# A change to a kernel

A Trainium2 kernel in raw Bass. Each change is traced through the code before it is run; then its result is given, and at the end why.

## The inputs

From the reference program:

~~~python
kernel_name = 'mk_conv_preact_d2_conv_nchw512_33f758'
_drawn_inputs = setup_inputs
def setup_inputs(seed: int = 0):
    np.random.seed(seed)
    _w = jnp.asarray
    def _rec_inputs():
        import jax
        import jax.numpy as jnp
        _gk = jax.random.key(seed)
        x = -0.000125 + 0.9999 * jax.random.normal(jax.random.fold_in(_gk, 1), (16, 512, 64, 64), jnp.float32)
        return x
    x = _rec_inputs()
    def _L0_conv_setup():
        import jax, jax.numpy as jnp
        import numpy as np
        KERNEL_SIZE = 5
        EPS = 1e-06
        def spatial_descriptor(x, k):
            b, c, h, w = x.shape
            p = k // 2
            xp = jnp.pad(x, ((0, 0), (0, 0), (p, p), (p, p)))
            corrs = [jnp.sum(x * jax.lax.dynamic_slice(xp, (0, 0, di, dj), (b, c, h, w)), axis=1) for di in range(k) for dj in range(k)]
            return jnp.stack(corrs, axis=1)
        key = jax.random.key(seed)
        k1, k2 = jax.random.split(key)
        b, c, h, w = (16, 512, 64, 64)
        hidden = 512
        input_dim = c + KERNEL_SIZE * KERNEL_SIZE
        x = jax.random.normal(k1, (b, c, h, w), dtype=jnp.float32)
        W = jax.random.normal(k2, (hidden, input_dim), dtype=jnp.float32) * (1.0 / np.sqrt(input_dim))
        bias = jnp.zeros((hidden,), dtype=jnp.float32)
        return {'x': x, 'W': W, 'bias': bias}
    _L0_conv_all = _L0_conv_setup()
    _L0_conv_in = {k: v for k, v in _L0_conv_all.items() if k in ('W', 'bias', )}
    del _L0_conv_all
    def _L1_conv_setup():
        import jax, jax.numpy as jnp
        import numpy as np
        KERNELS = (1, 3, 5, 7, 9, 11, 13)
        def _maxpool_same(x, k):
            if k == 1:
                return x
            return jax.lax.reduce_window(x, -jnp.inf, jax.lax.max, window_dimensions=(1, 1, k, k), window_strides=(1, 1, 1, 1), padding='SAME')
        key = jax.random.key(seed)
        k_x, k_w1, k_b1, k_w2, k_b2 = jax.random.split(key, 5)
        b, c, h, w = (8, 512, 64, 64)
        c16 = c // 16
        x = jax.random.normal(k_x, (b, c, h, w), dtype=jnp.float32)
        w1 = jax.random.normal(k_w1, (c16, c), dtype=jnp.float32) * (1.0 / np.sqrt(c))
        b1 = jax.random.normal(k_b1, (c16,), dtype=jnp.float32) * 0.1
        w2 = jax.random.normal(k_w2, (c, c16), dtype=jnp.float32) * (1.0 / np.sqrt(c16))
        b2 = jax.random.uniform(k_b2, (c,), dtype=jnp.float32, minval=0.0, maxval=6.0)
        return {'x': x, 'w1': w1, 'b1': b1, 'w2': w2, 'b2': b2}
    _L1_conv_all = _L1_conv_setup()
    _L1_conv_in = {k: v for k, v in _L1_conv_all.items() if k in ('w1', 'b1', 'w2', 'b2', )}
    del _L1_conv_all
    return {
        "x": x,
        "L0_conv_W": _L0_conv_in["W"],
        "L0_conv_bias": _L0_conv_in["bias"],
        "L1_conv_w1": _L1_conv_in["w1"],
        "L1_conv_b1": _L1_conv_in["b1"],
        "L1_conv_w2": _L1_conv_in["w2"],
        "L1_conv_b2": _L1_conv_in["b2"],
    }
def setup_inputs(seed=0):
    import zlib
    import numpy as np
    out = dict(_drawn_inputs(seed))
    spreads = {'L0_conv_bias': (0.0, 0.1)}
    factors = {'L1_conv_w1': 7.04, 'L1_conv_b1': 3.854}
    for name, (base, spread) in spreads.items():
        noise = np.random.default_rng([zlib.crc32(name.encode()), seed]).standard_normal(out[name].shape)
        drawn = base * np.exp(spread * noise) if base else spread * noise
        out[name] = jnp.asarray(drawn.astype(out[name].dtype))
    for name, factor in factors.items():
        out[name] = (out[name] * factor).astype(out[name].dtype)
    return out
~~~

## The kernel

This version passes the check below. Parts that the changes do not touch are left out, as marked.

~~~python
import numpy as np
from contextlib import ExitStack
import concourse.bass as bass
from concourse import mybir
P = 128
C, H, W = 512, 64, 64
PIX = H * W
CT = C // P
ROWS = 8
CH = H // ROWS
CW = ROWS * W
NB = H // 2
PAIRS = ROWS // 2
PRING = 2 * PAIRS
AFTER, SAME, BEFORE = range(3)
KS = 5
D = KS * KS
CG = 16
HID = 32
NCLS = 6
SC = 64.0
EPS = 1e-5
# ... lines 23 to 29 stand in the diff
REP = 3 * 32
QUADS = 4
QW = CW // QUADS
def const_arrays():
    p = np.arange(P)
    band = (np.abs(p[:, None] % W - p[None, :] % W) <= KS // 2).astype(np.float32)
    pick = np.zeros((P, 3, 2, QUADS, 32), np.float32)
    for role in range(3):
# ... lines 38 to 46 left out
    ident = np.eye(P, dtype=np.float32)
    before = (p[:, None] < p[None, :]).astype(np.float32)
# ... lines 49 to 51 left out
def turned_rows():
    rows = np.full((D * KS,), C, np.int64)
# ... lines 54 to 59 left out
def build(nc, x, wt, wturn, bias, w1t, b1, w2t, b2, consts, out):
    fp32, fp16, i32 = mybir.dt.float32, mybir.dt.float16, mybir.dt.int32
    ALU, ACT, AX = mybir.AluOpType, mybir.ActivationFunctionType, mybir.AxisListType
    B = x.shape[0]
    NC = B * CT
    NPL = NC * P
    NT = -(-(NC + NCLS - 1) // BUFS) * BUFS
    COLS = min(8, NC // 2)
    assert B >= 4 and NC % (2 * COLS) == 0
    nc.disable_value_cache = True
    x_v = x.rearrange("b (t p) h w -> b p t (h w)", p=P)
    wturn_v = wturn.rearrange("a (b n) -> (a b) n", n=C)[0:64, :].rearrange("(m q) n -> m (q n)", q=2)
# ... lines 72 to 77 stand in the diff
    with ctx:
        def sem(name):
            return ctx.enter_context(nc.semaphore(name))
        def sb(name, shape, dt):
            return ctx.enter_context(nc.sbuf_tensor(name, shape, dt))
        cst = sb("cst", [P, CONST_W], fp32)
        o = 0
        band = cst[:, o:o + P]; o += P
# ... lines 86 to 89 left out
        ident = cst[:, o:o + P]; o += P
        before = cst[:, o:o + P]; o += P
# ... lines 92 to 105 left out
        ARENA = 50944
        arena = sb("arena", [P, ARENA], fp32)
        pos = [0]
        def take(n):
            pos[0] += n
            assert pos[0] <= ARENA
            return arena[:, pos[0] - n:pos[0]]
        take(2 * CT * PIX)
        gh = take(CT * RING * CW // 2).bitcast(fp16).rearrange("p (t n) -> p t n", t=CT)
# ... lines 115 to 127 stand in the diff
        stage_w = arena[:, CT * PIX:CT * PIX + CT * C].rearrange("p (t n) -> p t n", t=CT)
        stage_d = arena[:, CT * PIX + CT * C:CT * PIX + (CT + 2) * C]
        def xs_quarter(par, q):
            return arena[:, bass.ds(par * (CT * PIX), CT * PIX)]\
# ... lines 132 to 156 left out
        tnum = v(NT)
        tcls = v(NT)
        recs = v(NC * REC).rearrange("p (n e) -> p n e", e=REC)
        assert pos[0] <= 2 * CT * PIX + CT * RING * CW
# ... lines 161 to 174 stand in the diff
        diag = v(2 * 3 * P).rearrange("p (s k n) -> p s k n", s=2, k=3)
        cls_i = v(NT).bitcast(i32)
        idx = v(BUFS).bitcast(i32)
        const_t = v(2)
        psum = ctx.enter_context(nc.psum_tensor("psum", [P, 8, 512], fp32))
        GRAM0, BANK_A, BANK_N = 4, 6, 7
# ... lines 181 to 183 left out
        x_loaded = [sem(f"x_loaded{q}") for q in range(4)]
# ... lines 185 to 196 left out
        s_after = sem("s_after")
# ... lines 198 to 205 left out
        grouped = [sem(f"grouped{h}") for h in range(2)]
        s_conv = sem("s_conv")
# ... lines 208 to 213 stand in the diff
        s_issue = sem("s_issue")
        s_carry = sem("s_carry")
# ... lines 216 to 225 left out
        s_at = sem("s_at")
        s_placed = sem("s_placed")
# ... lines 228 to 233 stand in the diff
        s_own = sem("s_own")
        s_pool = sem("s_pool")
# ... lines 236 to 244 left out
        def classed(a):
            return a.rearrange("p (k s) -> p s k", k=8)
        def by_column(a):
            return a.rearrange("p (s k) -> p s k", k=8)
# ... lines 249 to 256 left out
        def _(sp):
# ... lines 258 to 269 left out
            for q in range(4):
                sp.dma_start(xs_quarter(1, q), x_v[1, :, :, q * 1024:(q + 1) * 1024]).then_inc(x_loaded[q], 16)
            def regroup(i, c):
                n, half = i * CH + c, c % 2
                sp.wait_ge(s_th, n + 1)
                if not (isinstance(i, int) and i == 0 and c < 2):
                    sp.wait_ge(s_conv, (n - 1) * CT)
                for rep, src in ((0, fh), (1, fh), (2, fl)):
                    if rep == 2:
                        sp.wait_ge(s_t, n + 1)
                    for t in range(QUADS):
                        sp.dma_start(tpair[32 * rep:32 * rep + 32, half, t * QW:(t + 1) * QW],
                                     src[32 * t:32 * t + 32, half, :]).then_inc(grouped[half], 16)
            def store(i, q):
# ... lines 284 to 296 stand in the diff
                    if c % 2 == 0 and c:
                        store(i, c // 2 - 1)
                    if c < 2 and load_prev:
                        load(i - 1, 2 + c)
                    if c in (4, 6) and load_own:
                        load(i, c // 2 - 2)
# ... lines 303 to 308 stand in the diff
                sp.dma_start(w2_sb[0:HID, :], w2t[:, :]).then_inc(s_w12, 16)
                sp.dma_start(b1_sb[0:HID, :], b1.rearrange("(e a) -> e a", a=1)).then_inc(s_w12, 16)
                sp.dma_start(b2_sb, b2.rearrange("(t p) -> p t", p=P), allow_slow_non_contiguous=True).then_inc(s_w12, 16)
            image(0, prev=False, load_prev=False)
            with sp.Fori(1, B - 2) as i:
                image(i)
# ... lines 315 to 324 stand in the diff
                n0 = (i * CH + c) * CT
                slot = slice((c % RING) * CW, (c % RING + 1) * CW)
# ... lines 327 to 330 left out
            def image(i, last):
                for c in range(CH):
                    n = i * CH + c
                    half = c % 2
                    pool.wait_ge(s_fn, n + 1)
                    if not (isinstance(i, int) and i == 0 and c < 2):
                        pool.wait_ge(grouped[half], (i * (CH // 2) + c // 2) * GROUPED)
                    pool.sem_inc(s_issue, 1)
                    pool.tensor_copy(fh[:, half, :], fn).then_inc(s_th, 1)
                    pool.wait_ge(s_th, n + 1)
                    pool.tensor_tensor(fl[:, half, :], fn, fh[:, half, :], ALU.subtract).then_inc(s_t, 1)
                    if c + 3 < CH:
                        low_parts(i, c + 3)
                    elif not last:
                        low_parts(i + 1, c + 3 - CH)
# ... lines 346 to 351 left out
            pool.wait_ge(s_conv, B * CH * CT)
            pool.iota(plane_i.rearrange("p (n a) -> p n a", a=1), [[C, B], [P, CT]], base=0, channel_multiplier=1)\
                .then_inc(s_iota, 1)
            pool.iota(tnum_i, [[1, NT]], base=0, channel_multiplier=0).then_inc(s_iota, 1)
            pool.iota(lane_i, [[1, P]], base=0, channel_multiplier=0).then_inc(s_iota, 1)
# ... lines 357 to 362 stand in the diff
            def gather(t, b):
                pool.sem_inc(s_issue, 1)
                pool.memset(recs_in[:, b, :], 0.0)
                pool.tensor_copy(idx[:, b:b + 1], ids_i[:, bass.ds(t, 1)]).then_inc(s_idx, 1)
                pool.wait_ge(s_idx, t + 1)
                pool.sem_inc(s_issue, 1)
                with pool.If(class_of(t) < NCLS):
                    pool.indirect_dma_start(out=recs_in[:, b, :], out_offset=None, in_=rec_dram[:, :],
                                            in_offset=bass.IndirectOffsetOnAxis(ap=idx[:, b:b + 1], axis=0),
                                            bounds_check=NPL - 1, oob_is_err=False).then_inc(gathered[b], 16)
                    pool.indirect_dma_start(out=bufs[:, b, :], out_offset=None, in_=y_dram[:, :],
                                            in_offset=bass.IndirectOffsetOnAxis(ap=idx[:, b:b + 1], axis=0),
                                            bounds_check=NPL - 1, oob_is_err=False).then_inc(gathered[b], 16)
# ... lines 376 to 381 stand in the diff
                with pool.If(class_of(t) < NCLS):
                    pool.indirect_dma_start(out=out_rows[:, :],
                                            out_offset=bass.IndirectOffsetOnAxis(ap=idx[:, b:b + 1], axis=0),
                                            in_=bufs[:, b, :], in_offset=None,
                                            bounds_check=NPL - 1, oob_is_err=False).then_inc(written[b], 16)
# ... lines 387 to 392 stand in the diff
                if not (isinstance(t, int) and t + 2 >= NT):
                    gather(t + 2, (u + 2) % BUFS)
# ... lines 395 to 400 stand in the diff
            with pool.Fori(1, NT // BUFS - 1) as g:
                def turn_of(t, back):
                    return (g + (1 if back >= 0 else 0)) * 16
                for u in range(BUFS):
# ... lines 405 to 408 left out
            for b in range(BUFS):
                pool.wait_ge(written[b], NT // BUFS * 16)
        @block.scalar
        def _(act):
# ... lines 413 to 415 left out
            def normalise(i, c, first=False, between=None):
# ... lines 417 to 420 left out
                for ct in range(CT):
                    if not (isinstance(n0, int) and n0 + ct < 2):
                        act.wait_ge(s_gl, n0 + ct - 1)
                    act.sem_inc(s_carry_a, 1)
# ... lines 425 to 427 left out
                    act.activation(gh[:, ct, (c % RING) * CW:(c % RING + 1) * CW], piece, ACT.Identity,
                                   bias=gbias[:, ct:ct + 1], scale=grstd[:, ct:ct + 1]).then_inc(s_gh, 1)
                    if between and ct == 1:
                        between()
# ... lines 432 to 437 stand in the diff
                    act.wait_ge(s_added, n - 1)
                act.activation(relu[:, o % 2, :], psum[:, o, :], ACT.Relu, bias=bias_sb[:, o:o + 1],
# ... lines 440 to 448 stand in the diff
                    first = isinstance(n, int) and n == 0
                    act.wait_ge(s_pick, n + 1)
                    act.activation(sq, psum[:, BANK_A, 0:QW], ACT.Square).then_inc(s_sq, 1)
                    act.wait_ge(s_norm, n + 1)
                    act.activation(sq, psum[:, BANK_N, 0:QW], ACT.Sqrt, bias=epsd[:, :]).then_inc(s_root, 1)
                    if not first:
                        for o in range(CT):
                            conv_out(n - 1, o)
                    if c + 1 < CH:
                        turn = lambda: after(i, c + 1)
                    elif not last:
                        turn = lambda: after(i + 1, 0)
                    else:
                        turn = lambda: None
                    if c + 3 < CH:
                        normalise(i, c + 3, first=first, between=turn)
                    elif not last:
                        normalise(i + 1, c + 3 - CH, between=turn)
                    else:
                        turn()
                    if c == STATS_AT and not last:
                        group_root(i + 1)
# ... lines 471 to 480 left out
            for o in range(CT):
                conv_out(B * CH - 1, o)
            act.wait_ge(s_smm, 2)
            act.activation(sr, psum[:, 1, 0:NC], ACT.Sqrt, bias=epsg[:, :]).then_inc(s_sroot, 1)
            def pad_plane(t, u):
# ... lines 486 to 498 stand in the diff
                    act.wait_ge(s_res, (t - 1) * 8)
                for k in range(3):
                    act.activation(diag[:, s, k, :], ident, ACT.Copy, scale=recs_in[:, u, k:k + 1])
                act.activation(const_t[:, s:s + 1], recs_in[:, u, 3:4], ACT.Copy).then_inc(s_diag, 1)
# ... lines 503 to 514 left out
            def class_of(t):
                return act.value_load(cls_i[0:1, bass.ds(t, 1)], min_val=0, max_val=NCLS)
# ... lines 517 to 540 left out
        def _(dve):
            def split_conv_weights():
                dve.wait_ge(s_const, 48)
                dve.tensor_scalar(stage_w, stage_w, SC, None, ALU.mult).then_inc(s_wsplit, 1)
# ... lines 545 to 548 left out
            def split_descriptor_weights():
                dve.wait_ge(s_wd_in, 48)
                dve.tensor_scalar(stage_d[0:REP, :], stage_d[0:REP, :], SC, None, ALU.mult).then_inc(s_wsplit, 1)
                dve.wait_ge(s_wsplit, 4)
# ... lines 553 to 564 stand in the diff
                dve.wait_ge(s_vchain, b + 1)
                dve.sem_inc(s_carry, 1)
                for ct in range(CT):
                    last = dve.bn_aggr(aggx[:, ct, :], bnx[:, ct, :, :].rearrange("p c s -> p (c s)"))
                last.then_inc(s_xagg, 1)
            def group_spreads(i):
# ... lines 571 to 573 left out
                dve.tensor_copy(gm[:, :], psum[:, BANK_N, 0:CT]).then_inc(s_vchain, 1)
# ... lines 575 to 577 left out
                dve.tensor_tensor(gd[:, :], gd[:, :], gd[:, :], ALU.mult).then_inc(s_vchain, 1)
                dve.wait_ge(s_vchain, b + 4)
                dve.tensor_tensor(gd[:, :], gd[:, :], aggx[:, :, 1], ALU.add).then_inc(s_xagg, 1)
            def group_values(i):
# ... lines 582 to 585 left out
                dve.tensor_tensor(grs[:, :], gd[:, :], gd[:, :], ALU.mult).then_inc(s_vchain, 1)
                dve.wait_ge(s_vchain, b + 6)
                dve.scalar_tensor_tensor(grs[:, :], psum[:, BANK_N, CT:2 * CT], EPS, grs[:, :],
                                         ALU.add, ALU.mult).then_inc(s_vchain, 1)
                dve.wait_ge(s_vchain, b + 7)
                dve.tensor_scalar(grs[:, :], grs[:, :], -0.5 * SC, 1.5 * SC, ALU.mult, ALU.add).then_inc(s_newton, 1)
                dve.wait_ge(s_newton, 3 * i + 1)
                dve.tensor_tensor(grstd[:, :], grs[:, :], gd[:, :], ALU.mult).then_inc(s_newton, 1)
                dve.wait_ge(s_newton, 3 * i + 2)
                dve.scalar_tensor_tensor(gbias[:, :], gm[:, :], -1.0, grstd[:, :], ALU.mult, ALU.mult)\
                    .then_inc(s_newton, 1)
# ... lines 597 to 616 stand in the diff
                y = xs(o, c * CW, CW, i % 2)
                dve.wait_ge(s_relu, n + 1)
# ... lines 619 to 624 stand in the diff
                dve.reciprocal(sq, sq).then_inc(s_rinv, 1)
                dve.wait_ge(s_rinv, n + 1)
                if not (isinstance(n, int) and n == 0):
                    dve.wait_ge(s_t, n)
                dve.tensor_tensor(fn, psum[:, BANK_A, 0:QW], sq, ALU.mult).then_inc(s_fn, 1)
            def masks_of(i, c, between):
                if not (isinstance(i, int) and i == 0 and c == 0):
                    dve.wait_ge(s_pick, i * CH + c)
                for k in range(PAIRS):
# ... lines 634 to 640 stand in the diff
                    elif first:
                        res = []
                    else:
                        res = [lambda o=o: residual(i - 1, CH - 1, o) for o in range(CT)]
                    between = [[lambda: descriptor(i, c)], res[0:1], res[1:2], res[2:4]]
                    if c + 1 < CH:
                        masks_of(i, c + 1, between)
                    elif not last:
                        masks_of(i + 1, 0, between)
                    else:
                        for fs_ in between:
                            for f in fs_:
# ... lines 653 to 661 stand in the diff
                        group_spreads(i + 1)
                        group_values(i + 1)
            def keep_stats(i):
                dve.wait_ge(s_y, (i + 1) * CH * CT)
                dve.sem_inc(s_carry, 1)
# ... lines 667 to 672 left out
            def sort_planes():
# ... lines 674 to 724 left out
                for k in range(NCLS):
                    cols = slice(k * NC, (k + 1) * NC)
# ... lines 727 to 737 left out
                for k in range(NCLS):
                    cols = slice(k * NC, (k + 1) * NC)
# ... lines 740 to 747 left out
                def place(g, u):
# ... lines 749 to 751 left out
                    cols = bass.ds(g * COLS, COLS)
# ... lines 753 to 758 left out
                    dve.sem_inc(s_carry, 1)
# ... lines 760 to 764 left out
                if NC // COLS > 2:
                    with dve.Fori(1, NC // (2 * COLS)) as h:
                        for u in range(2):
                            place(h * 2 + u, u)
# ... lines 769 to 774 stand in the diff
                link(dve.scalar_tensor_tensor(ids, psum[:, 6, 0:NT], -1.0, empty, ALU.add, ALU.add))
                dve.tensor_copy(ids_i, ids).then_inc(s_sorted, 1)
            OWN = 22
            def pools(t, s, k):
                used = [0]
                def op(dst, a, b, wait=True, signal=s_own):
                    if wait and used[0]:
                        dve.wait_ge(s_own, t * OWN + used[0])
                    ins = dve.tensor_tensor(dst, a, b, ALU.max)
                    ins.then_inc(signal, 1)
# ... lines 785 to 791 stand in the diff
                        op(mid(w, 0, 30 + r), mid(m, 0, 30 + r), mid(m, 1, 30 + r))
                        core = w
                    if r == 4:
                        op(mid(m, 0, 32), mid(w, 0, 32), mid(w, 2, 32))
                        core = m
                    if r in (3, 5):
                        op(mid(w, 0, 14 + (r + 1) // 2, 1), mid(m, 1, 14 + (r + 1) // 2, 2),
                           mid(m, 2, 14 + (r + 1) // 2, 2))
                        if r == 5:
                            op(mid(w, 0, 16, 1), mid(w, 0, 16, 1), mid(w, 1, 16, 1))
                        op(mid(m, 0, 16, 2), mid(w, 0, 16, 1), mid(m, 0, 16, 2))
# ... lines 803 to 826 stand in the diff
                cls_t = dve.value_load(cls_i[0:1, bass.ds(t, 1)], min_val=0, max_val=NCLS)
                def waits():
                    dve.wait_ge(s_ypad, t + 1)
                    if not (isinstance(t, int) and t < 2):
                        dve.wait_ge(s_mix, (t - 1) * 8)
                    if not (isinstance(t, int) and t == 0):
                        dve.wait_ge(s_pool, t)
                def branch(lo, hi):
                    if lo == hi:
                        waits()
                        if lo == NCLS:
                            dve.sem_inc(s_own, OWN)
                            dve.sem_inc(s_rows, 1)
                            dve.sem_inc(s_pool, 1)
# ... lines 841 to 846 left out
                    with dve.Else():
                        branch(mid + 1, hi)
                branch(0, NCLS)
# ... lines 850 to 857 stand in the diff
                    split_descriptor_weights()
            group_sums(0)
# ... lines 860 to 879 stand in the diff
                dve.memset(small[:, s, :, 0:W + 2:W + 1], LOWEST).then_inc(s_pads, 1)
# ... lines 881 to 887 left out
        def _(pe):
            def product(dst, w, m, k, nk):
                return pe.matmul(dst, w, m, start=(k == 0), stop=(k == nk - 1))
            def gram(i, t):
# ... lines 892 to 894 left out
                for col, ring, n in gram_parts(t):
                    for ct in range(CT):
                        sh, sl = gh[:, ct, own:own + 2 * W], gl[:, ct, own:own + 2 * W]
                        mh, ml = gh[:, ct, ring:ring + n], gl[:, ct, ring:ring + n]
                        dst = psum[:, GRAM0 + t % 2, col:col + n]
                        product(dst, sh, mh, 3 * ct, 3 * CT)
                        product(dst, sh, ml, 3 * ct + 1, 3 * CT)
                        last = product(dst, sl, mh, 3 * ct + 2, 3 * CT)
                last.then_inc(s_gram, 1)
            def conv(i, c, o):
# ... lines 905 to 907 left out
                for ct in range(CT):
                    h, l = wh[:, ct, o * P:(o + 1) * P], wl[:, ct, o * P:(o + 1) * P]
                    dst = psum[:, o, :]
                    pe.matmul(dst, h, gh[:, ct, slot], start=(ct == 0), stop=False)
                    pe.matmul(dst, h, gl[:, ct, slot], start=False, stop=False)
                    last = pe.matmul(dst, l, gh[:, ct, slot], start=False, stop=(ct == CT - 1))
                if o == CT - 1:
                    last.then_inc(s_chunk_used, 1)
            def picks(i, c):
# ... lines 917 to 928 stand in the diff
                                .rearrange("p (q u r j) -> p r q u j", q=2, r=2, j=8)
                            last = pe.matmul(dst[:, e, :, u0:u1, :], pick[:, role, e, t, :], src[:, t, e, :, u0:u1, :],
                                             start=(e == 0 and k == 0), stop=True, skip_group_check=True)
                last.then_inc(s_pick, 1)
            def turn_blocks(i, c):
                pe.wait_ge(s_masked, i * NB + PAIRS * (c + 1))
                if isinstance(i, int) and i == 0 and c == 0:
                    pe.wait_ge(s_vchain, STATS_CHAIN)
                else:
# ... lines 938 to 944 stand in the diff
                if c == STATS_AT + 1 and not last:
                    pe.wait_ge(s_vchain, (i + 2) * STATS_CHAIN)
                pe.matmul(psum[:, BANK_N, 0:QW], ssum, sq, start=True, stop=True).then_inc(s_norm, 1)
            def tail(i, c):
                half = c % 2
                pe.wait_ge(grouped[half], (i * (CH // 2) + c // 2 + 1) * GROUPED)
                src = tpair[0:REP, half, :].rearrange("p (t q s) -> p q t s", t=QUADS, q=2)
                for o in range(CT):
                    dst = psum[:, o, :].rearrange("p (s t q) -> p q t s", t=QUADS, q=2)
                    for par in range(2):
                        last = pe.matmul(dst[:, par], wd[0:REP, par * C + o * P:par * C + (o + 1) * P],
                                         src[:, par], start=False, stop=True, skip_group_check=True)
                    last.then_inc(s_conv, 1)
# ... lines 958 to 965 left out
            def image(i, last):
                for c in range(CH):
                    nxt = (i, c + 1) if c + 1 < CH else None if last else (i + 1, 0)
                    convs = list(range(CT))
                    picks(i, c)
                    if nxt:
                        pe.wait_ge(s_gl, (i * CH + min(c + 3, CH)) * CT if c + 1 < CH else ((i + 1) * CH + 2) * CT)
                        gram(nxt[0], PAIRS * nxt[1])
                    norm(i, c, last)
                    if nxt:
                        gram(nxt[0], PAIRS * nxt[1] + 1)
                    if c:
                        tail(i, c - 1)
                    elif not (isinstance(i, int) and i == 0):
                        tail(i - 1, CH - 1)
                    if nxt:
                        gram(nxt[0], PAIRS * nxt[1] + 2)
                        gram(nxt[0], PAIRS * nxt[1] + 3)
                        conv(i, c, convs.pop(0))
                        turn_blocks(*nxt)
                    for n, o in enumerate(convs):
                        conv(i, c, o)
                        if c == STATS_AT and not last and n == 0:
                            group_average(i + 1)
                    if c == STATS_AT and not last:
                        group_spread(i + 1)
# ... lines 992 to 1013 left out
            for ct in range(CT):
                last = product(psum[0:HID, 2, 0:B], w1_sb[:, ct, :], gap[:, :, ct], ct, CT)
            last.then_inc(s_smm, 1)
            pe.wait_ge(s_sstat, 4)
            for ct in range(CT):
                last = pe.matmul(psum[:, 3, ct * B:(ct + 1) * B], w2_sb[0:HID, ct * P:(ct + 1) * P], hid[0:HID, :],
# ... lines 1020 to 1024 left out
            def place(g, u):
                pe.wait_ge(s_at, g + 1)
                for j in range(COLS):
                    last = pe.matmul(psum[:, 6, 0:NT], at_lane[:, u, j, :], at_tile[:, u, j, :],
# ... lines 1029 to 1085 left out
~~~

## The check

Each version is built for the chip and then run in the instruction-level simulator with its race detector on. The run must end, and the outputs must be finite and agree with the reference within bounds. A version can fail by a data race, a semaphore race, a deadlock, NaN or inf, wrong values, a read of memory that it has not written, or a refusal by the build. The simulator fills memory that was never written with NaN and refuses most reads of bytes that still belong to an earlier tile.

## Change 1, to the kernel above

~~~diff
--- before.py
+++ after.py
@@ -23,7 +23,9 @@
 EPS_D = 1e-6
 RING = 4
 LOWEST = -3.4028234663852886e38
-PADC = 6
+PADC = 4
+PADY = 2
+PADR = 6
 REC = 4
 MAGIC = 1.5 * 2.0 ** 23
 BUFS = 4
@@ -72,6 +74,8 @@
     out_rows = out.rearrange("b c h w -> (b c) (h w)")
     y_dram = nc.dram_tensor("y_planes", [NPL, PIX], fp32, kind="Internal").ap()
     y_v = y_dram.rearrange("(b t p) n -> b p t n", t=CT, p=P)
+    wide_dram = nc.dram_tensor("wide_planes", [NPL, PIX], fp32, kind="Internal").ap()
+    wide_v = wide_dram.rearrange("(b t p) n -> b p t n", t=CT, p=P)
     no_out = nc.dram_tensor("no_out", [NT, REC], fp32, kind="Internal").ap()
     rec_dram = nc.dram_tensor("plane_records", [NPL, REC], fp32, kind="Internal").ap()
     ctx = ExitStack()
@@ -115,13 +119,19 @@
         gl = take(CT * RING * CW // 2).bitcast(fp16).rearrange("p (t n) -> p t n", t=CT)
         g32 = take(2 * CW).rearrange("p (s n) -> p s n", s=2)
         bq_off = pos[0]
-        bq = take(3 * PRING * P).rearrange("p (r n) -> p r n", r=3)
+        bq_at = [0, PAIRS * P, 2 * PAIRS * P]
+        bq_all = take(2 * PAIRS * P + PRING * P)
+        bq = [bq_all[:, 0:PAIRS * P], bq_all[:, PAIRS * P:2 * PAIRS * P], bq_all[:, 2 * PAIRS * P:]]
         sq = take(QW)
         fn = take(QW)
         fh = take(QW).bitcast(fp16).rearrange("p (s n) -> p s n", s=2)
         fl = take(QW).bitcast(fp16).rearrange("p (s n) -> p s n", s=2)
         tpair = take(CW).bitcast(fp16).rearrange("p (s n) -> p s n", s=2)
-        relu = take(2 * CW).rearrange("p (s n) -> p s n", s=2)
+        pairs_f = take(CT * ROWS * (W // 2 + 1))
+        pairs_m = pairs_f.rearrange("p (t h w) -> p t h w", t=CT, h=ROWS)
+        relu = pairs_f[:, 0:2 * CW].rearrange("p (s n) -> p s n", s=2)
+        wide_f = take(CT * CW)
+        wide = wide_f.rearrange("p (t h w) -> p t h w", t=CT, h=ROWS)
         wh = take(CT * C // 2).bitcast(fp16).rearrange("p (t n) -> p t n", t=CT)
         wl = take(CT * C // 2).bitcast(fp16).rearrange("p (t n) -> p t n", t=CT)
         wd = take(2 * C // 2).bitcast(fp16)
@@ -161,14 +171,15 @@
         pos[0] = 0
         bufs = v(BUFS * PIX).rearrange("p (b n) -> p b n", b=BUFS)
         WP = W + 2 * PADC
-        ypad_f = v(H * WP)
+        source = v(PIX)
+        ypad_f = v((H + 2 * PADY) * WP)
         ypad = ypad_f.rearrange("p (h w) -> p h w", w=WP)
-        hbuf_f = v((H + 2 * PADC) * W)
+        hbuf_f = v((H + 2 * PADR) * W)
         hbuf = hbuf_f.rearrange("p (h w) -> p h w", w=W)
         small_f = v(2 * H * (W + 2))
         small = small_f.rearrange("p (s h w) -> p s h w", s=2, h=H)
         big = v(2 * PIX).rearrange("p (s n) -> p s n", s=2)
-        half_m, half_w = v(36 * W), v(36 * W)
+        half_m = v(36 * W)
         ids = v(NT)
         ids_i = v(NT).bitcast(i32)
         recs_in = v(BUFS * REC).rearrange("p (b e) -> p b e", e=REC)
@@ -208,6 +219,11 @@
         s_relu = sem("s_relu")
         s_added = sem("s_added")
         s_y = sem("s_y")
+        s_pairs = sem("s_pairs")
+        s_middle = sem("s_middle")
+        s_wide = sem("s_wide")
+        s_order = sem("s_order")
+        wide_stored = sem("wide_stored")
         s_ymv = sem("s_ymv")
         s_yagg = sem("s_yagg")
         s_newton = sem("s_newton")
@@ -228,6 +244,7 @@
         s_pads = sem("s_pads")
         s_idx = sem("s_idx")
         gathered = [sem(f"gathered{b}") for b in range(BUFS)]
+        sourced = sem("sourced")
         written = [sem(f"written{b}") for b in range(BUFS)]
         s_ypad = sem("s_ypad")
         s_rows = sem("s_rows")
@@ -284,13 +301,23 @@
                 sp.wait_ge(s_y, i * (CH * CT) + (q + 1) * 2 * CT)
                 sp.dma_start(y_v[bass.ds(i, 1), :, :, q * 1024:(q + 1) * 1024].rearrange("b p t n -> p (b t) n"),
                              xs_quarter(i % 2, q)).then_inc(y_stored[q], 16)
+            def store_wide(i, c):
+                sp.wait_ge(s_wide, i * CH + c + 1)
+                sp.dma_start(wide_v[bass.ds(i, 1), :, :, c * CW:(c + 1) * CW].rearrange("b p t n -> p (b t) n"),
+                             wide_f.rearrange("p (t n) -> p t n", t=CT)).then_inc(wide_stored, 16)
             def load(i, q):
+                sp.wait_ge(s_wide, i * CH + 2 * q + 2)
+                sp.sem_inc(s_order, 1)
                 sp.wait_ge(y_stored[q], (i + 1) * 16)
                 sp.dma_start(xs_quarter(i % 2, q),
                              x_v[bass.ds(i + 2, 1), :, :, q * 1024:(q + 1) * 1024].rearrange("b p t n -> p (b t) n"))\
                   .then_inc(x_loaded[q], 16)
             def image(i, prev=True, load_prev=True, load_own=True):
                 for c in range(CH):
+                    if c >= 2:
+                        store_wide(i, c - 2)
+                    elif prev:
+                        store_wide(i - 1, CH + c - 2)
                     regroup(i, c)
                     if c == 0 and prev:
                         store(i - 1, 3)
@@ -303,6 +330,7 @@
                     if c == 2 and not (load_prev or load_own):
                         second_layer_weights()
             def second_layer_weights():
+                sp.wait_ge(s_wide, (B - 1) * CH)
                 for q in range(4):
                     sp.wait_ge(y_stored[q], 16 * (B - 1))
                 sp.dma_start(w1_sb, w1t.rearrange("(t p) e -> p t e", p=P)).then_inc(s_w12, 16)
@@ -315,10 +343,13 @@
             image(B - 2, load_own=False)
             image(B - 1, load_prev=False, load_own=False)
             store(B - 1, 3)
+            for c in (CH - 2, CH - 1):
+                store_wide(B - 1, c)
             sp.wait_ge(s_recs, 1)
             sp.dma_start(rec_dram.rearrange("(n p) e -> p n e", p=P), recs).then_inc(s_rec, 16)
             for q in range(4):
                 sp.wait_ge(y_stored[q], 16 * B)
+            sp.wait_ge(wide_stored, 16 * B * CH)
         @block.gpsimd
         def _(pool):
             def low_parts(i, c):
@@ -357,6 +388,7 @@
             pool.wait_ge(s_sorted, 1)
             for q in range(4):
                 pool.wait_ge(y_stored[q], 16 * B)
+            pool.wait_ge(wide_stored, 16 * B * CH)
             pool.wait_ge(s_rec, 16)
             def class_of(t):
                 return pool.value_load(cls_i[0:1, bass.ds(t, 1)], min_val=0, max_val=NCLS)
@@ -376,6 +408,19 @@
                 with pool.Else():
                     pool.dma_start(bufs[0:1, b, 0:REC], rec_dram[0:1, :]).then_inc(gathered[b], 16)
                     pool.dma_start(recs_in[0:1, b, :], rec_dram[0:1, :]).then_inc(gathered[b], 16)
+            def gather_source(t, b):
+                if not (isinstance(t, int) and t == 0):
+                    pool.wait_ge(s_ypad, t)
+                pool.sem_inc(s_issue, 1)
+                with pool.If(class_of(t) < 2):
+                    pool.dma_start(source[0:1, 0:REC], rec_dram[0:1, :]).then_inc(sourced, 16)
+                with pool.Else():
+                    with pool.If(class_of(t) < NCLS):
+                        pool.indirect_dma_start(out=source, out_offset=None, in_=wide_dram[:, :],
+                                                in_offset=bass.IndirectOffsetOnAxis(ap=idx[:, b:b + 1], axis=0),
+                                                bounds_check=NPL - 1, oob_is_err=False).then_inc(sourced, 16)
+                    with pool.Else():
+                        pool.dma_start(source[0:1, 0:REC], rec_dram[0:1, :]).then_inc(sourced, 16)
             def scatter(t, b):
                 pool.wait_ge(s_res, (t + 1) * 8)
                 pool.sem_inc(s_issue, 1)
@@ -387,6 +432,8 @@
                 with pool.Else():
                     pool.dma_start(no_out[bass.ds(t, 1), :], bufs[0:1, b, 0:REC]).then_inc(written[b], 16)
             def step(t, u):
+                if not (isinstance(t, int) and t + 1 >= NT):
+                    gather_source(t + 1, (u + 1) % BUFS)
                 if not (isinstance(t, int) and t < 2):
                     pool.wait_ge(written[(u + 2) % BUFS], ((t - 2) // BUFS + 1) * 16 if isinstance(t, int)
                                  else turn_of(t, u - 2))
@@ -395,6 +442,7 @@
                 if not (isinstance(t, int) and t < 1):
                     scatter(t - 1, (u - 1) % BUFS)
             gather(0, 0)
+            gather_source(0, 0)
             gather(1, 1)
             for u in range(BUFS):
                 step(u, u)
@@ -432,6 +480,8 @@
             def conv_out(chunk, o):
                 n = chunk * CT + o
                 act.wait_ge(s_conv, n + 1)
+                if o < 2 and not (isinstance(chunk, int) and chunk == 0):
+                    act.wait_ge(s_middle, chunk)
                 if isinstance(n, int) and n < 2:
                     pass
                 else:
@@ -440,9 +490,8 @@
                                scale=1.0 / (SC * SC)).then_inc(s_relu, 1)
             def after(i, c):
                 act.wait_ge(s_turned, i * CH + c + 1)
-                half = (c % 2) * PAIRS * P
                 n = (PAIRS - 1) * P if c == CH - 1 else PAIRS * P
-                act.activation(bq[:, AFTER, half:half + n], psum[:, BANK_N, 0:n], ACT.Copy).then_inc(s_after, 1)
+                act.activation(bq[AFTER][:, 0:n], psum[:, BANK_N, 0:n], ACT.Copy).then_inc(s_after, 1)
             def image(i, last):
                 for c in range(CH):
                     n = i * CH + c
@@ -486,13 +535,23 @@
                 act.wait_ge(gathered[u], turns_done(t, u))
                 if not (isinstance(t, int) and t == 0):
                     act.wait_ge(s_rows, t)
-                with act.If(class_of(t) < NCLS):
-                    act.activation(ypad[:, :, PADC:PADC + W], bufs[:, u, :].rearrange("p (h w) -> p h w", w=W),
-                                   ACT.Copy).then_inc(s_ypad, 1)
+                with act.If(class_of(t) < 2):
+                    spread(bufs[:, u, :], t)
                 with act.Else():
-                    if not (isinstance(t, int) and t == 0):
-                        act.wait_ge(s_ypad, t)
-                    act.sem_inc(s_ypad, 1)
+                    with act.If(class_of(t) < NCLS):
+                        act.wait_ge(sourced, (t + 1) * 16)
+                        spread(source, t)
+                    with act.Else():
+                        if not (isinstance(t, int) and t == 0):
+                            act.wait_ge(s_ypad, t)
+                        act.sem_inc(s_ypad, 1)
+            def spread(plane, t):
+                rows_ = plane.rearrange("p (h w) -> p h w", w=W)
+                inside = ypad[:, PADY:PADY + H, :]
+                act.activation(inside[:, :, PADC:PADC + W], rows_, ACT.Copy)
+                act.activation(inside[:, :, 0:PADC], rows_[:, :, 0:1].to_broadcast([P, H, PADC]), ACT.Copy)
+                act.activation(inside[:, :, PADC + W:WP], rows_[:, :, W - 1:W].to_broadcast([P, H, PADC]), ACT.Copy)\
+                    .then_inc(s_ypad, 1)
             def diagonals(t, u):
                 s = u % 2
                 if not (isinstance(t, int) and t < 2):
@@ -553,12 +612,11 @@
                 dve.tensor_copy(wd[0:REP, :], stage_d[0:REP, :]).then_inc(s_wsplit, 1)
                 dve.wait_ge(s_wsplit, 5)
                 dve.tensor_tensor(wd[32:64, :], stage_d[32:64, :], wd[32:64, :], ALU.subtract).then_inc(s_wsplit, 1)
-            def x_stats(i, q, ct):
-                if ct == 0:
-                    dve.wait_ge(x_loaded[q], (i + 1) * 16)
-                for c in (2 * q, 2 * q + 1):
+            def x_stats(i, c):
+                dve.wait_ge(x_loaded[c // 2], (i + 1) * 16)
+                for ct in range(CT):
                     last = dve.bn_stats(bnx[:, ct, c, :], xs(ct, c * CW, CW, i % 2))
-                if q == 3 and ct == CT - 1:
+                if c == CH - 1:
                     last.then_inc(s_vchain, 1)
             def group_sums(i):
                 b = i * STATS_CHAIN
@@ -597,20 +655,16 @@
             def mask(i, t):
                 dve.wait_ge(s_gram, i * NB + t + 1)
                 bank = GRAM0 + t % 2
-                same, before_ = (t % PRING) * P, ((t + 1) % PRING) * P
-                if t + 1 < NB and before_:
-                    base = bq_off + SAME * PRING * P + same
-                    dst = arena[:, base:base + 2 * (PRING + 1) * P]\
+                same, before_ = bq_at[SAME] + t % PAIRS * P, bq_at[BEFORE] + (t + 1) % PRING * P
+                if t + 1 < NB:
+                    dst = arena[:, bq_off + same:bq_off + 2 * before_ - same]\
                         .rearrange("p (r n) -> p r n", r=2)[:, :, 0:P]
                     dve.tensor_tensor(dst.rearrange("p r (k s) -> p r s k", k=8),
                                       psum[:, bank, 0:2 * P].rearrange("p (r s k) -> p r s k", r=2, k=8),
                                       band.rearrange("p (s k) -> p s k", k=8).unsqueeze(1).to_broadcast([P, 2, 16, 8]),
                                       ALU.mult).then_inc(s_masked, 1)
                     return
-                if t + 1 < NB:
-                    dve.tensor_tensor(classed(bq[:, BEFORE, before_:before_ + P]), by_column(psum[:, bank, P:2 * P]),
-                                      by_column(band), ALU.mult)
-                dve.tensor_tensor(classed(bq[:, SAME, same:same + P]), by_column(psum[:, bank, 0:P]),
+                dve.tensor_tensor(classed(bq_all[:, same:same + P]), by_column(psum[:, bank, 0:P]),
                                   by_column(band), ALU.mult).then_inc(s_masked, 1)
             def residual(i, c, o):
                 n = (i * CH + c) * CT + o
@@ -619,6 +673,27 @@
                 dve.tensor_tensor(y, y, relu[:, o % 2, :], ALU.add).then_inc(s_added, 1)
                 dve.wait_ge(s_added, n + 1)
                 dve.bn_stats(bny[:, o, c, :], y).then_inc(s_y, 1)
+            def wide_rows(i, c):
+                n = i * CH + c
+                y = arena[:, bass.ds(i % 2 * (CT * PIX), CT * PIX)]\
+                    .rearrange("p (t h w) -> p t h w", t=CT, w=W)[:, :, c * ROWS:(c + 1) * ROWS, :]
+                half = W // 2
+                dve.wait_ge(s_added, (n + 1) * CT)
+                dve.tensor_tensor(pairs_m[:, :, :, 1:half], y[:, :, :, 1:W - 2:2], y[:, :, :, 2:W - 1:2], ALU.max)\
+                    .then_inc(s_pairs, 1)
+                dve.tensor_copy(pairs_m[:, :, :, 0:half + 1:half], y[:, :, :, 0:W:W - 1]).then_inc(s_pairs, 1)
+                dve.wait_ge(s_pairs, n * 4 + 2)
+                if not (isinstance(n, int) and n == 0):
+                    dve.wait_ge(wide_stored, n * 16)
+                dve.tensor_tensor(wide[:, :, :, 0:W:2], pairs_m[:, :, :, 0:half], pairs_m[:, :, :, 1:half + 1],
+                                  ALU.max).then_inc(s_middle, 1)
+                dve.wait_ge(s_middle, n + 1)
+                dve.tensor_tensor(wide[:, :, :, 1:W - 2:2], wide[:, :, :, 0:W - 3:2], y[:, :, :, 3:W:2], ALU.max)\
+                    .then_inc(s_pairs, 1)
+                dve.tensor_copy(wide[:, :, :, W - 1:W], wide[:, :, :, W - 2:W - 1]).then_inc(s_pairs, 1)
+                dve.wait_ge(s_pairs, n * 4 + 4)
+                dve.tensor_tensor(wide[:, :, :, 2:W:2], wide[:, :, :, 2:W:2], y[:, :, :, 0:W - 3:2], ALU.max)\
+                    .then_inc(s_wide, 1)
             def descriptor(i, c):
                 n = i * CH + c
                 dve.wait_ge(s_root, n + 1)
@@ -634,7 +709,8 @@
                     mask(i, PAIRS * c + k)
                     for f in between[k]:
                         f()
-            def image(i, first, last):
+            def image(i, first=False, left=2):
+                last = left == 0
                 for c in range(CH):
                     if c > 0:
                         res = [lambda o=o: residual(i, c - 1, o) for o in range(CT)]
@@ -653,9 +729,19 @@
                                 f()
                     if c == 0 and not first:
                         keep_stats(i - 1)
-                    if c < 4 and not last:
-                        for ct in range(CT):
-                            x_stats(i + 1, c, ct)
+                    if c > 0:
+                        wide_rows(i, c - 1)
+                    elif not first:
+                        wide_rows(i - 1, CH - 1)
+                    if c == 0 and first:
+                        for e in range(3):
+                            x_stats(1, e)
+                    if c < 4 and left >= 1:
+                        x_stats(i + 1, c + 3)
+                        if c == 3:
+                            x_stats(i + 1, CH - 1)
+                    elif c > 4 and left >= 2:
+                        x_stats(i + 2, c - 5)
                     if c == STATS_AT - 1 and not last:
                         group_sums(i + 1)
                     if c == STATS_AT and not last:
@@ -769,6 +855,7 @@
                 link(dve.tensor_scalar(tcls, tnum, tincl[:, 0:1], None, ALU.is_ge))
                 for k in range(1, NCLS):
                     link(dve.scalar_tensor_tensor(tcls, tnum, tincl[:, k:k + 1], tcls, ALU.is_ge, ALU.add))
+                dve.wait_ge(wide_stored, 16 * B * CH)
                 dve.tensor_copy(cls_i, tcls)
                 dve.wait_ge(s_placed, NC // COLS)
                 link(dve.tensor_scalar(empty, psum[:, 6, 0:NT], 0.0, NPL + 1.0, ALU.is_equal, ALU.mult))
@@ -785,7 +872,7 @@
                     if signal is s_own:
                         used[0] += 1
                 def window(src, mid, dst, r, signal=s_own):
-                    m, w = half_m, half_w
+                    m, w = half_m, big[:, s, :]
                     op(mid(m, 0, 31 + r), src(1 - r, 31 + r), src(2 - r, 31 + r))
                     core = m
                     if r in (2, 4):
@@ -803,24 +890,41 @@
                         op(mid(m, 1, 16, 2), mid(w, 0, 16, 1), mid(m, r, 16, 2), wait=False)
                     op(dst(0), mid(core, 0, 32), src(-r, 32))
                     op(dst(1), mid(core, 0, 32), src(1 + r, 32), wait=False, signal=signal)
+                planes = ypad[:, PADY:PADY + H, :]
                 def cols(i, n):
-                    return ypad[:, :, PADC + i:PADC + i + 2 * n - 1:2]
+                    return planes[:, :, PADC + i:PADC + i + 2 * n - 1:2]
                 def cols_mid(a, i, n, step=1):
                     return a.rearrange("p (h w) -> p h w", w=36)[:, :, i:i + step * (n - 1) + 1:step]
                 def rows(i, n):
-                    return hbuf[:, PADC + i:PADC + i + 2 * n - 1:2, :]
+                    return hbuf[:, PADR + i:PADR + i + 2 * n - 1:2, :]
+                def source_rows(i, n):
+                    return ypad[:, PADY + i:PADY + i + 2 * n - 1:2, PADC:PADC + W]
                 def rows_mid(a, i, n, step=1):
                     return a.rearrange("p (h w) -> p h w", w=W)[:, i:i + step * (n - 1) + 1:step, :]
                 sm_, bg = small[:, s, :, :], big[:, s, :].rearrange("p (h w) -> p h w", w=W)
-                inner = hbuf[:, PADC:PADC + H, :]
-                window(cols, cols_mid, lambda e: inner[:, :, e::2], max(k, 1), signal=s_rows)
+                inner = hbuf[:, PADR:PADR + H, :]
+                small_rows = lambda e: sm_[:, e::2, 1:W + 1]
+                def shifted(d):
+                    return planes[:, :, PADC + d:PADC + d + W]
+                if k < 2:
+                    window(cols, cols_mid, lambda e: inner[:, :, e::2], 1, signal=s_rows)
+                elif k == 2:
+                    window(source_rows, rows_mid, small_rows, k, signal=s_rows)
+                elif k < 5:
+                    op(inner, shifted(2 - k), shifted(k - 2), signal=s_rows)
+                else:
+                    core = cols_mid(half_m, 0, 32)
+                    op(core, cols(-2, 32), cols(3, 32))
+                    op(inner[:, :, 0::2], core, cols(-3, 32))
+                    op(inner[:, :, 1::2], core, cols(4, 32), wait=False, signal=s_rows)
                 dve.wait_ge(s_rows, t + 1)
                 if k == 0:
                     window(rows, rows_mid, lambda e: bg[:, e::2, :], 1, signal=s_pool)
                 else:
-                    window(rows, rows_mid, lambda e: sm_[:, e::2, 1:W + 1], k)
+                    if k != 2:
+                        window(rows, rows_mid, small_rows, k)
                     op(inner, sm_[:, :, 0:W], sm_[:, :, 2:W + 2])
-                    op(bg, hbuf[:, PADC - 1:PADC - 1 + H, :], hbuf[:, PADC + 1:PADC + 1 + H, :], signal=s_pool)
+                    op(bg, hbuf[:, PADR - 1:PADR - 1 + H, :], hbuf[:, PADR + 1:PADR + 1 + H, :], signal=s_pool)
                 assert used[0] <= OWN
                 dve.sem_inc(s_own, OWN - used[0])
             def tile(t, s):
@@ -850,8 +954,8 @@
             dve.memset(epsd[:, :], EPS_D * SC * SC)
             dve.memset(epsg[:, :], EPS)
             for q in range(4):
-                for ct in range(CT):
-                    x_stats(0, q, ct)
+                for e in range(2):
+                    x_stats(0, 2 * q + e)
                 if q == 0:
                     split_conv_weights()
                 if q == 1:
@@ -860,20 +964,21 @@
             group_spreads(0)
             group_values(0)
             masks_of(0, 0, [[]] * PAIRS)
-            image(0, True, False)
-            if B > 2:
-                with dve.Fori(1, B - 1) as i:
-                    image(i, False, False)
-            image(B - 1, False, True)
+            image(0, first=True)
+            with dve.Fori(1, B - 2) as i:
+                image(i)
+            image(B - 2, left=1)
+            image(B - 1, left=0)
             for o in range(CT):
                 residual(B - 1, CH - 1, o)
+            wide_rows(B - 1, CH - 1)
             keep_stats(B - 1)
             sort_planes()
             for q in range(4):
                 dve.wait_ge(y_stored[q], 16 * B)
-            for side in (slice(0, PADC), slice(PADC + W, WP)):
-                dve.memset(ypad[:, :, side], LOWEST)
-            for side in (slice(0, PADC), slice(PADC + H, H + 2 * PADC)):
+            for side in (slice(0, PADY), slice(PADY + H, H + 2 * PADY)):
+                dve.memset(ypad[:, side, :], LOWEST)
+            for side in (slice(0, PADR), slice(PADR + H, H + 2 * PADR)):
                 dve.memset(hbuf[:, side, :], LOWEST)
             dve.wait_ge(s_rec, 16)
             for s in range(2):
@@ -917,12 +1022,12 @@
                 pe.wait_ge(s_after, i * CH + c + 1)
                 if not (isinstance(i, int) and i == 0 and c == 0):
                     pe.wait_ge(s_fn, i * CH + c)
-                half = (c % 2) * PAIRS * P
                 for e in range(2):
                     for k, role in enumerate((BEFORE, AFTER, SAME)):
                         u0 = 1 if role == BEFORE and c == 0 else 0
                         u1 = PAIRS - 1 if role == AFTER and c == CH - 1 else PAIRS
-                        src = bq[:, role, half:half + PAIRS * P]\
+                        half = c % 2 * PAIRS * P if role == BEFORE else 0
+                        src = bq[role][:, half:half + PAIRS * P]\
                             .rearrange("p (u t q r j) -> p t r q u j", t=QUADS, q=2, r=2, j=8)
                         for t in range(QUADS):
                             dst = psum[32 * t:32 * t + 32, BANK_A, 0:QW]\
@@ -938,7 +1043,7 @@
                     pe.wait_ge(s_root, i * CH + c)
                 for t in range(PAIRS * c, min(PAIRS * (c + 1), NB - 1)):
                     last = pe.transpose(classed(psum[:, BANK_N, (t % PAIRS) * P:(t % PAIRS + 1) * P]),
-                                        bq[:, BEFORE, ((t + 1) % PRING) * P:((t + 1) % PRING + 1) * P], ident)
+                                        bq[BEFORE][:, ((t + 1) % PRING) * P:((t + 1) % PRING + 1) * P], ident)
                 last.then_inc(s_turned, 1)
             def norm(i, c, last):
                 pe.wait_ge(s_sq, i * CH + c + 1)
~~~

### Trace

1. The diff in order.
 - Constants: `PADC` 4, `PADY` 2, `PADR` 6.
 - DRAM: `wide_dram`, `wide_v`.
 - Arena: AFTER and SAME halved to 4 blocks, BEFORE keeps 8; `relu` aliases `pairs_f`; `wide_f` added; `source` added; `half_w` gone.
 - Semaphores: `s_pairs`, `s_middle`, `s_wide`, `s_order`, `wide_stored`, `sourced`.
 - SP: `store_wide`, and extra waits in `load` and `second_layer_weights`.
 - Pool: `gather_source`.
 - ACT: `s_middle` wait, single-buffered AFTER, `spread`.
 - DVE: `x_stats` per chunk and earlier, one-instruction `mask`, `wide_rows`, new pooling branches.
 - PE: new `bq` indices.

2. Space in the first layout. 32768 + 4096 + 4096 + 1024 + 2048 (`bq_all`) + 128·4 + 512 + 1056 + 2048 + 1024 + 1024 + 512 = 50720 floats, under 50944 by 896 bytes. Last layout with NC = 64, NT = 72: 16384 + 4096 + 68·72 = 4896, + 76·64 = 4864, + 8448 + 8192 + 2304 + 72 + 72 + 16 + 768 + 72 + 4 + 2 = 50190. Both fit, and the arena itself does not grow.

3. `mask` destinations. `bq_at` = 0, 512, 1024. At t = 0, same = 512 and before = 1152, stride 640. At t = 6, same = 768, before = 1920; the slice ends at 3072, outside `bq_all` but inside the arena, and `[:, :, 0:P]` touches only 768 and 1920. At t = 7, same = 896, before = 1024, stride 128, so the blocks do not overlap. t = 31 takes the single write. Can SAME be overwritten while PE reads it? `masks_of(i, c)` waits `s_pick` at i·CH + c, which is picks of chunk c-1. For AFTER, `after(i, c + 1)` follows `act.wait_ge(s_pick, n + 1)` on ACT. Both halvings are covered.

4. `wide_rows` by hand. `pairs[j]` = max(y[2j-1], y[2j]) for 31 values, ends y[0] and y[63]. Even column 2j gets y[2j-1..2j+2], then y[2j-2]. Odd 2j+1 adds y[2j+3] to the even value, and column 63 copies column 62 before the last maximum: y[61..63]. Radius 2 everywhere. Waits are n·4+2 and n·4+4 on `s_pairs` with four increments per chunk; the odd columns follow the `s_middle` wait. Every count agrees.

5. `relu` over `pairs_f`. ACT writes relu for chunk n with o = 0 after `act.wait_ge(s_middle, chunk)`, so the pairs of chunk n-1 have been read. DVE's own earlier relu reads precede its pairs writes. Could this wait lock up? At ACT iteration n, conv_out(n-1) needs wide_rows(n-2), placed in DVE iteration n-1, whose residuals need conv_out(n-2), one ACT iteration earlier. It moves forward.

6. SP against DVE. wide_rows(n) waits for `wide_stored` n·16, the store of n-1, issued at the head of SP chunk n+1. Before it, SP passes regroup(n), which needs only descriptor(n). At an image edge, store_wide(i-1, 6) is at c = 0 and store_wide(i-1, 7) at c = 1. `load(i, 0)` at c = 4 needs `s_wide` i·8+2, and `load(i-1, 3)` at c = 1 needs i·8, just reached by the store_wide wait. Only one wide store is in flight, so the shared semaphore is unambiguous. No cycle appears.

7. `x_stats`. Image 0 runs e = 0, 1, 2 of image 1, then 3 to 7. At c = 5, 6, 7 it takes 0, 1, 2 of image 2, loaded by `load(0, 0)` and `load(0, 1)` at SP chunks 4 and 6. Does e = 0 of i+2 overwrite `bnx` before `group_sums(i + 1)`? `STATS_AT` is not printed; ACT's normalise(i+1, 0) at c = 5 needs values whose root is taken at the end of iteration `STATS_AT`, and e = 7 comes at c = 3, so it is 4 and the sums are at c = 3. Image B-2 has `left=1` and B-1 none. Each chunk is counted once.

8. Pooling. k = 2: rows of the radius-2 plane, reaching rows -2 to 65, covered by `PADY`. k = 3: shifts ±1. k = 4: shifts ±2. k = 5: shifts -2 and 3 with -3 or 4; the last column index is 4 + 66 = 70 of 72. Replicated columns hold y[0..2] or y[61..63], inside every such window. `window` uses `big` as `w` only with `rows_mid` (4096 = 64·64); `cols_mid` comes with r = 1, and the printed r-guarded uses of `w` do not apply there. `big[s]` is released by the `s_mix` wait. Values are right.

9. `spread` writes only the inner rows while the DVE memsets take rows 0, 1, 66, 67, so they are disjoint. The next plane waits `s_rows`. The final layout's reuse of the wide buffer is behind `dve.wait_ge(wide_stored, 16 * B * CH)`.

10. `source`. Each turn issues one DMA with 16 on `sourced`. For class below 2 and class 6 it is `pool.dma_start(source[0:1, 0:REC], rec_dram[0:1, :])`. Who waits for it? ACT waits `sourced` only in the class 2 to 5 branch. For class below 2 ACT spreads `bufs` and increments `s_ypad`; for class 6 it only increments. The next `gather_source` waits `s_ypad` ≥ t alone.

11. So with t and t+1 both of class 6 the order is: DMA t writes partition 0, floats 0 to 3; `s_ypad` reaches t+1 without touching that DMA; DMA t+1 writes the same 16 bytes. Does queue order help? The Trainium skill, on DMA bandwidth and descriptors, says two DMAs through the same engine or queue are not ordered in their writes and only the completion semaphore orders them. Pool has no wait on `sourced` anywhere printed. The waits on `written` and `gathered` belong to other DMAs.

12. Does the case occur? 64 tiles' worth of planes, with at most five more tiles because classes can end in partial ones, make at most 69 of NT = 72, so t = 69, 70, 71 are empty whatever the data. Any run of class 0 or 1 tiles does the same. A last class-1 dummy followed by a class-2 gather also collides: the late dummy could land over the first four floats, though ACT's wait for the full total precedes its read, so only the two writes are unordered. By contrast the old dummy output goes to `no_out[bass.ds(t, 1), :]`, a distinct row each turn.

13. Can the ACT wait at (t+1)·16 be met by the wrong increments? The total needs every earlier dummy too, and t+1 is not issued before ACT passes, so there is no semaphore ambiguity.

14. Weighing. Chunk-phase waits, space, values and progress all close. What stays open is write against write on `source[0:1, 0:REC]` between consecutive turns, present on every input. The remaining doubt is whether the detector takes one Pool queue as ordered. The forecast is a data race.

Verdict before the run: it fails with a data race (chance of passing: 42 in 100).

### Result

The version failed with a data race.

~~~text
RaceCondition: Single-core race (core 0)
WRITE(arena) without proper synchronization with prior op WRITE(arena) that updates sourced to 16, but this WRITE only waited on sourced >= 0. Both are SDMA packets (numbered per (queue, engine) ring, over the whole run, in the order their producers registered them): prior is packets on SWDGE queue 0 (qPoolDynamic) engines 0,1,2,3,4,5,6,7,8,9,10,11,12,13,14,15 (#2 on engine 0); current is packets on SWDGE queue 0 (qPoolDynamic) engines 0,1,2,3,4,5,6,7,8,9,10,11,12,13,14,15 (#5 on engine 0): same ring (engine 0), but no packet from #2 up to (not including) #5 carries DMB or WB, and a bit on the [cut]
Prior Instruction I-1851 :  PL DMACopy out=[dt.float32@arena_set+16384:[[50944, 1], [1, 4], [1, 1]]] in=[dt.float32@plane_records_set:[[1, 4], [1, 1], [1, 1]]] queue=qPoolDynamic mode=Copy oob_is_err=True cce_op=AluOpType.bypass single_packet=False ant_dge_precooked=False  update:S[sourced]+=16
Current Instruction I-1910 :  PL DMACopy out=[dt.float32@arena_set+16384:[[50944, 1], [1, 4], [1, 1]]] in=[dt.float32@plane_records_set:[[1, 4], [1, 1], [1, 1]]] queue=qPoolDynamic mode=Copy oob_is_err=True cce_op=AluOpType.bypass single_packet=False ant_dge_precooked=False  update:S[sourced]+=16
~~~

## Trying a fix

Step 11 found this fault. In the message, prior DMA I-1851 raises `sourced` to 16, while current DMA I-1910 waited only for 0. Their `arena_set+16384` output is `source[0:1, 0:REC]`. Pool can wait for the earlier total, and for the last turn's DMA before it ends.

~~~diff
--- before.py
+++ after.py
@@ -412,4 +412,5 @@
                 if not (isinstance(t, int) and t == 0):
                     pool.wait_ge(s_ypad, t)
+                    pool.wait_ge(sourced, t * 16)
                 pool.sem_inc(s_issue, 1)
                 with pool.If(class_of(t) < 2):
@@ -457,4 +458,5 @@
             for b in range(BUFS):
                 pool.wait_ge(written[b], NT // BUFS * 16)
+            pool.wait_ge(sourced, NT * 16)
         @block.scalar
         def _(act):
~~~

Before turn t writes `source`, turns 0 to t-1 have contributed exactly 16·t, so every pair of dummy and gather writes is ordered. Those DMAs are already issued and depend on nothing later, so the wait adds no cycle; the final total is NT·16. No storage changes. The remaining risk is a hidden fault in the new pooling branches or in counts that rest on left-out lines, since the run stopped at the second source DMA. Chance of passing: 80 in 100.

The patched version passed the check.

The run confirms that the fill writes are now ordered and that no further fault shows in the simulator; the patched version was not run on a chip. The patch cures the fault. After a filler in `source`, Pool now waits for it to land before it issues the next turn's DMA into `source`. The run does not show that the final `pool.wait_ge(sourced, NT * 16)` is needed for the last turn.

## Why change 1 failed

The deciding rule is the Trainium skill's page on DMA bandwidth and descriptors: one queue does not order the writes of two DMAs, and the completion semaphore does. Before the change `source` did not exist; the fillers of `gather` are covered by `act.wait_ge(gathered[u], turns_done(t, u))`, which stands before the class branch.

On a chip the reported pair is harmless, because both write the same record into bytes nobody reads. The same gap before a class 2 to 5 gather is not: a late filler could replace the plane's first four floats in partition 0 before ACT reads them (not run).

The trace in hindsight. Steps 10 and 11 decided it. Step 11 illustrated it with two class 6 turns; step 12 added runs of class 0 or 1, likely the arm the message met first. Step 12's last class 1 filler before a class 2 gather is the case that matters on a chip.

Recounted and holding: 50720 and 50190 floats, the `mask` offsets 512, 1152, 768, 1920, 3072, the `s_pairs` counts, column 70 of 72, and at most 69 of 72 turns used.

Step 6 says that `regroup(n)` needs only `descriptor(n)`. That is too narrow: `sp.wait_ge(s_conv, (n - 1) * CT)` also waits for the tail of chunk n-2. That tail does not wait for `wide_rows(n)`, so no cycle follows from it.

Step 7 inferred the unprinted `STATS_AT`. The result settles step 14's doubt: the detector does not take two DMA writes on one Pool queue as ordered. The patched version's pass also supports the closures on space, progress and values in the simulator.

To carry over. When a branch issues a filler DMA only to keep a semaphore count even, check that the next DMA into the same bytes is ordered after that filler's completion, by its own wait or through another engine's, on every branch, including those whose consumer skips the wait.
